# Fifth spike compare of the last output unit moved from the vector engine to the scalar engine as Relu plus Sign

A Trainium2 kernel in raw Bass, reviewed for correctness before it was run.

## The reference

~~~python
import numpy as np
import jax
import jax.numpy as jnp
def _softmax(x, axis=-1):
    return jax.nn.softmax(x, axis=axis)
def _gelu(x):
    return jax.nn.gelu(x, approximate=True)
def _silu(x):
    return jax.nn.silu(x)
def _sigmoid(x):
    return jax.nn.sigmoid(x)
def _layernorm(x, axis=-1, eps=1e-05):
    m = jnp.mean(x, axis=axis, keepdims=True)
    v = jnp.var(x, axis=axis, keepdims=True)
    return (x - m) / jnp.sqrt(v + eps)
def _scatter_add(tgt, idx, src, axis=0):
    return tgt.at[idx].add(src)
def _segment_sum(src, seg, n):
    return jax.ops.segment_sum(src, seg, n)
kernel_name = 'mk_flamingo_gated_d1_seqx_r2_d42bd2'
def setup_inputs(seed: int=0):
    np.random.seed(seed)
    _w = jnp.asarray
    def _rec_inputs():
        import jax
        import jax.numpy as jnp
        _rk = jax.random.key(seed)
        x = 0.001912 + 0.9994 * jax.random.normal(jax.random.fold_in(_rk, 1), (8, 224, 512), jnp.float32)
        _lenS = 224 - jax.random.randint(jax.random.fold_in(_rk, 7), (8,), 0, max(1, 224 // 4) + 1, jnp.int32)
        _lenS2 = 750 - jax.random.randint(jax.random.fold_in(_rk, 8), (8,), 0, max(1, 750 // 4) + 1, jnp.int32)
        _ctx_1024P = jax.random.normal(jax.random.fold_in(_rk, 11), (8, 16, 512), jnp.float32)
        _ctx_1024c = jax.random.dirichlet(jax.random.fold_in(_rk, 511), 0.3 * jnp.ones((16,), jnp.float32), (8, 750))
        _ctx_1024t = jnp.einsum('bsk,bkd->bsd', _ctx_1024c, _ctx_1024P)
        _ctx_1024t = _ctx_1024t * jax.lax.rsqrt(jnp.mean(jnp.square(_ctx_1024t)) + 1e-12) * 0.953939
        ctx_1024 = -0.000125008 + 0.999885 * (_ctx_1024t + 0.3 * jax.random.normal(jax.random.fold_in(_rk, 611), (8, 750, 512), jnp.float32))
        _g = jax.random.normal(jax.random.fold_in(_rk, 9001), (2, 1), jnp.float32)
        _g = jnp.sign(_g) * jnp.maximum(jnp.abs(_g), 1.0) + (_g == 0) * 1.0
        g_xattn = _g[0]
        g_ffn = _g[1]
        return (x, ctx_1024, g_xattn, g_ffn)
    x, ctx_1024, g_xattn, g_ffn = _rec_inputs()
    def _L0_xattn_setup():
        import jax, jax.numpy as jnp
        import numpy as np
        D_MODEL = 512
        D_HEAD = 64
        NHEADS = 8
        IN_DIM = D_HEAD * NHEADS
        EPS = 1e-05
        def layernorm(x, g, b):
            mu = jnp.mean(x, axis=-1, keepdims=True)
            var = jnp.var(x, axis=-1, keepdims=True)
            return (x - mu) * jax.lax.rsqrt(var + EPS) * g + b
        key = jax.random.key(seed)
        ks = jax.random.split(key, 8)
        B, M, L = (4, 4096, 64)
        x = jax.random.normal(ks[0], (B, M, D_MODEL), dtype=jnp.float32)
        latents = jax.random.normal(ks[1], (B, L, D_MODEL), dtype=jnp.float32)
        s = 1.0 / np.sqrt(D_MODEL)
        Wq = jax.random.normal(ks[2], (D_MODEL, IN_DIM), dtype=jnp.float32) * s
        Wkv = jax.random.normal(ks[3], (D_MODEL, 2 * IN_DIM), dtype=jnp.float32) * s
        Wout = jax.random.normal(ks[4], (IN_DIM, D_MODEL), dtype=jnp.float32) * (1.0 / np.sqrt(IN_DIM))
        gm = jnp.ones((D_MODEL,), jnp.float32)
        bm = jnp.zeros((D_MODEL,), jnp.float32)
        gl = jnp.ones((D_MODEL,), jnp.float32)
        bl = jnp.zeros((D_MODEL,), jnp.float32)
        return {'x': x, 'latents': latents, 'Wq': Wq, 'Wkv': Wkv, 'Wout': Wout, 'gm': gm, 'bm': bm, 'gl': gl, 'bl': bl}
    _L0_xattn_all = _L0_xattn_setup()
    _L0_xattn_in = {k: v for k, v in _L0_xattn_all.items() if k in ('Wq', 'Wkv', 'Wout', 'gm', 'bm', 'gl', 'bl')}
    del _L0_xattn_all
    def _L0_ffn_setup():
        import jax, jax.numpy as jnp
        import numpy as np
        import math
        BETA = 0.9
        THRESHOLD = 1.0
        NUM_STEPS = 5
        ALPHA = 2.0
        @jax.custom_vjp
        def spike_fn(u):
            return (u > 0).astype(u.dtype)
        def _spike_fwd(u):
            return (spike_fn(u), u)
        def _spike_bwd(u, g):
            s = jnp.pi / 2.0 * ALPHA * u
            return (g * (ALPHA / 2.0) / (1.0 + s * s),)
        spike_fn.defvjp(_spike_fwd, _spike_bwd)
        key = jax.random.key(seed)
        k1, k2, k3 = jax.random.split(key, 3)
        n_embd = 512
        x = jax.random.normal(k1, (4, 1024, n_embd), dtype=jnp.float32)
        W_fc = jax.random.normal(k2, (4 * n_embd, n_embd), dtype=jnp.float32) / math.sqrt(n_embd)
        W_proj = jax.random.normal(k3, (n_embd, 4 * n_embd), dtype=jnp.float32) / math.sqrt(4 * n_embd)
        return {'x': x, 'W_fc': W_fc, 'W_proj': W_proj}
    _L0_ffn_all = _L0_ffn_setup()
    _L0_ffn_in = {k: v for k, v in _L0_ffn_all.items() if k in ('W_fc', 'W_proj')}
    del _L0_ffn_all
    return {'x': x, 'ctx_1024': ctx_1024, 'g_xattn': g_xattn, 'g_ffn': g_ffn, 'L0_xattn_Wq': _L0_xattn_in['Wq'], 'L0_xattn_Wkv': _L0_xattn_in['Wkv'], 'L0_xattn_Wout': _L0_xattn_in['Wout'], 'L0_xattn_gm': _L0_xattn_in['gm'], 'L0_xattn_bm': _L0_xattn_in['bm'], 'L0_xattn_gl': _L0_xattn_in['gl'], 'L0_xattn_bl': _L0_xattn_in['bl'], 'L0_ffn_W_fc': _L0_ffn_in['W_fc'], 'L0_ffn_W_proj': _L0_ffn_in['W_proj']}
def reference(x, ctx_1024, g_xattn, g_ffn, L0_xattn_Wq, L0_xattn_Wkv, L0_xattn_Wout, L0_xattn_gm, L0_xattn_bm, L0_xattn_gl, L0_xattn_bl, L0_ffn_W_fc, L0_ffn_W_proj):
    import jax
    import jax.numpy as jnp
    def _L0_xattn_ref(x, latents, Wq, Wkv, Wout, gm, bm, gl, bl):
        import jax, jax.numpy as jnp
        import numpy as np
        D_MODEL = 512
        D_HEAD = 64
        NHEADS = 8
        IN_DIM = D_HEAD * NHEADS
        EPS = 1e-05
        def layernorm(x, g, b):
            mu = jnp.mean(x, axis=-1, keepdims=True)
            var = jnp.var(x, axis=-1, keepdims=True)
            return (x - mu) * jax.lax.rsqrt(var + EPS) * g + b
        scale = D_HEAD ** (-0.5)
        xn = layernorm(x, gm, bm)
        ln = layernorm(latents, gl, bl)
        q = ln @ Wq
        kv_input = jnp.concatenate([xn, ln], axis=-2)
        kv = kv_input @ Wkv
        k, v = jnp.split(kv, 2, axis=-1)
        def heads(t):
            B, S, _ = t.shape
            return t.reshape(B, S, NHEADS, D_HEAD).transpose(0, 2, 1, 3)
        q, k, v = (heads(q), heads(k), heads(v))
        q = q / scale
        sim = jnp.einsum('bhid,bhjd->bhij', q, k)
        sim = sim - jax.lax.stop_gradient(jnp.max(sim, axis=-1, keepdims=True))
        attn = jax.nn.softmax(sim, axis=-1)
        out = jnp.einsum('bhij,bhjd->bhid', attn, v)
        B, H, L, dh = out.shape
        out = out.transpose(0, 2, 1, 3).reshape(B, L, H * dh)
        return out @ Wout
    def _L0_ffn_ref(x, W_fc, W_proj):
        import jax, jax.numpy as jnp
        import numpy as np
        import math
        BETA = 0.9
        THRESHOLD = 1.0
        NUM_STEPS = 5
        ALPHA = 2.0
        @jax.custom_vjp
        def spike_fn(u):
            return (u > 0).astype(u.dtype)
        def _spike_fwd(u):
            return (spike_fn(u), u)
        def _spike_bwd(u, g):
            s = jnp.pi / 2.0 * ALPHA * u
            return (g * (ALPHA / 2.0) / (1.0 + s * s),)
        spike_fn.defvjp(_spike_fwd, _spike_bwd)
        h = jnp.square(jax.nn.relu(jnp.einsum('bsd,fd->bsf', x, W_fc)))
        y = jnp.einsum('bsf,df->bsd', h, W_proj)
        def step(mem, _):
            reset = jax.lax.stop_gradient(spike_fn(mem - THRESHOLD))
            mem_new = BETA * mem + y - reset * THRESHOLD
            spk = spike_fn(mem_new - THRESHOLD)
            return (mem_new, spk)
        mem0 = jnp.zeros_like(y)
        _, spks = jax.lax.scan(step, mem0, None, length=NUM_STEPS)
        return jnp.sum(spks, axis=0) / NUM_STEPS
    x = x + jnp.tanh(g_xattn[0]) * _L0_xattn_ref(ctx_1024, _layernorm(x, axis=-1), L0_xattn_Wq, L0_xattn_Wkv, L0_xattn_Wout, L0_xattn_gm, L0_xattn_bm, L0_xattn_gl, L0_xattn_bl)
    x = x + jnp.tanh(g_ffn[0]) * _L0_ffn_ref(_layernorm(x, axis=-1), L0_ffn_W_fc, L0_ffn_W_proj)
    return x
_drawn_inputs = setup_inputs
def setup_inputs(seed=0):
    import zlib
    import numpy as np
    out = dict(_drawn_inputs(seed))
    spreads = {'L0_xattn_gm': (1.0, 0.2),
     'L0_xattn_bm': (0.0, 0.1),
     'L0_xattn_gl': (1.0, 0.2),
     'L0_xattn_bl': (0.0, 0.1)}
    factors = {}
    for name, (base, spread) in spreads.items():
        noise = np.random.default_rng([zlib.crc32(name.encode()), seed]).standard_normal(out[name].shape)
        drawn = base * np.exp(spread * noise) if base else spread * noise
        out[name] = jnp.asarray(drawn.astype(out[name].dtype))
    for name, factor in factors.items():
        out[name] = (out[name] * factor).astype(out[name].dtype)
    return out
~~~

## The kernel before

This version passed the check below.

Parts that the change does not touch are left out, as marked.

~~~python
from contextlib import ExitStack
import numpy as np
import concourse.bass as bass
from concourse import mybir
F32 = mybir.dt.float32
F32R = mybir.dt.float32r
BF16 = mybir.dt.bfloat16
ALU = mybir.AluOpType
ACT = mybir.ActivationFunctionType
AX = mybir.AxisListType
P = 128
EPS = 1e-5
LOWEST = -3.0e38
BETA = 0.9
THRESHOLD = 1.0
STEPS = 5
def spike_levels():
    beta, threshold = np.float32(BETA), np.float32(THRESHOLD)
    def spikes(y):
        mem, n = np.float32(0.0), 0
        for _ in range(STEPS):
            reset = threshold if mem > threshold else np.float32(0.0)
# ... lines 23 to 25 left out
    levels = []
    for i in range(1, STEPS + 1):
        lo, hi = 0, int(np.float32(2.0 * THRESHOLD).view(np.uint32))
        while hi - lo > 1:
            mid = (lo + hi) // 2
            if spikes(np.uint32(mid).view(np.float32)) < i:
                lo = mid
            else:
# ... lines 34 to 36 left out
LEVELS = spike_levels()
def flamingo_block(nc, x, ctx_in, g_xattn, g_ffn, Wq, Wkv, Wout, gm, bm, gl, bl, WfcT, WprojT, out):
    B, L, D = x.shape
    T = ctx_in.shape[1]
    F = WfcT.shape[1]
    DH = 64
    HEADS = D // DH
    DC = D // P
    LT = L // 2
    CTX_TILES = 6
    CT = (T - 4 * P) // 2
    TILES = CTX_TILES + 2
    KEYS = T + L
    HALF = 512
    XO = 2
    XS = 8
    LINE = 16
    PAIRS = HEADS // 2
    SQ = 32
    QB = 2 * L // SQ
    QSCALE = float(DH) ** 0.5
    VOFF = 96
    HP = P // 2
    ROWS = [P] * 4 + [CT] * 2 + [LT] * 2
    AT = [sum(ROWS[:t]) for t in range(TILES)]
    OUT_ROWS = (P, L - P)
    XW = 1024
    STEPS_S = TILES // 2
    COPIES = 2 * STEPS_S
    FOLDS = 2 * (STEPS_S - 1)
    VF = 6
    VL = TILES - VF
    GROUP_AT = [0, 4 * P, KEYS]
    PASSES = ((0, 0), (0, 1), (1, 0))
    TG = 512
    GROUPS = -(-B * L // TG)
    LAST_TG = B * L - (GROUPS - 1) * TG
    FC = F // P
    assert 4 * P + 2 * CT == T and CT <= P and XS + KEYS + XO <= XW and HALF == 4 * P and D == 512
    assert 0 < LAST_TG <= TG // 2 and DC == 4 and LAST_TG % P == 0 and GROUPS == 4
    TOK = [TG, TG, LAST_TG, TG]
    NT = [n // P for n in TOK]
    T0 = [sum(NT[:g]) for g in range(GROUPS + 1)]
    FINAL = GROUPS - 1
    UNITS = [(0, 0, TG, 0), (1, 0, TG, 1), (2, 0, TG, 2), (3, 0, TG // 2, 3), (3, TG // 2, TG // 2, 0)]
    MOMENTS = [11, 11, 8]
    SMALL = TOK.index(LAST_TG)
    x_flat = x.rearrange("b l d -> (b l) d")
    out_flat = out.rearrange("b l d -> (b l) d")
    x1_dram = nc.dram_tensor("x1_scratch", (B * L, D), F32, kind="Internal").ap()
    keep = ExitStack()
    with keep:
        def sb(stack, name, shape, dt=F32):
            return stack.enter_context(nc.sbuf_tensor(name, shape, dt))
        def sem(name):
            return keep.enter_context(nc.semaphore(name))
# ... lines 93 to 103 left out
        rmax = sb(keep, "rmax", [P, QB])
        eps = sb(keep, "eps", [P, 3])
        nmu = sb(keep, "nmu", [P, TILES])
        nmr = sb(keep, "nmr", [P, TILES])
# ... lines 108 to 111 left out
        score = keep.enter_context(nc.psum_tensor("score", [P, 4, 512], F32))
        work = [keep.enter_context(nc.psum_tensor(f"work{i}", [P, 512], F32)) for i in range(2)]
        maxes = keep.enter_context(nc.psum_tensor("maxes", [P, 512], F32))
        heads_out = keep.enter_context(nc.psum_tensor("heads_out", [P, 512], F32))
# ... lines 116 to 139 left out
        zt = sb(bb, "zt", [P, 4, D])
        zT = sb(bb, "zT", [P, 2, DC, TG], F32R)
        wf = sb(bb, "wf", [P, 2, FC, DC * P], F32R)
        neuron = sb(bb, "neuron", [P, 2 * DC * TG])
        relu = sb(bb, "relu", [P, 2, TG])
        h32 = sb(bb, "h32", [P, 2, TG])
        hT = sb(bb, "hT", [P, 3, 2, TG], F32R)
        wp = sb(bb, "wp", [P, 2, FC, D], F32R)
        fin = sb(bb, "fin", [P, 4, D])
        spikes = sb(bb, "spikes", [P, DC * TG], BF16)
        ysmall = sb(bb, "ysmall", [P, DC * LAST_TG])
        bb.close()
        UPS = 6
        LAG = 2
        SLOTS = 8
        PIECES = [("up", j) for j in range(UPS)] + [("down", j) for j in range(UPS - LAG)]
# ... lines 156 to 158 left out
        AHEAD = 2 * UPS + 2
        def with_neurons(j):
            at = AHEAD + 2 * (j - UPS)
            return range(at, min(at + 2, len(PIECES)))
        EARLY = 4
        def lo_ready(n):
# ... lines 165 to 179 left out
        def h_part(g, j, part):
            return wf[:, part, j, :] if g == FINAL else hT[:, j % 3, part, 0:TOK[g]]
        FIRST = [(0, 0), (1, 0), (0, 1), (1, 1), (0, 2), (1, 2), (2, 0), (2, 1)]
        FIRST_FREE = {(0, 2): 2, (1, 2): 3, (2, 1): 5}
        FIRST_SHIFTS = [(0, 0), (1, 0), (0, 2), (1, 2), (2, 0)]
        LATE_SHIFTS = [(2, 2), (3, 0), (3, 2)]
# ... lines 186 to 254 left out
        mxT_mm = sem("mxT_mm")
        qmax_done = sem("qmax_done")
        mxb_mm = sem("mxb_mm")
        sub_done = sem("sub_done")
        exp_done = sem("exp_done")
        dchain = sem("dchain")
        dsum_done = sem("dsum_done")
        last_sum = sem("last_sum")
        pv_mm = sem("pv_mm")
        pv_done = sem("pv_done")
        rden_done = sem("rden_done")
        on_done = sem("on_done")
        ohi_done = sem("ohi_done")
        o_done = sem("o_done")
        wo_mm = sem("wo_mm")
        x1_done = [sem(f"x1_done{i}") for i in range(2)]
        res_in = [sem(f"res_in{i}") for i in range(2)]
        x1_out = [sem(f"x1_out{i}") for i in range(2)]
        fw_in = [sem(f"fw_in{i}") for i in range(SLOTS)]
        fw_hi = sem("fw_hi")
        fw_lo = sem("fw_lo")
        fw_lo_early = sem("fw_lo_early")
        zt_in = sem("zt_in")
        fin_in = sem("fin_in")
        g_bn = sem("g_bn")
        g_mv = sem("g_mv")
        g_ve = sem("g_ve")
        g_rstd = sem("g_rstd")
        g_root = sem("g_root")
        z_done = sem("z_done")
        zt_mm = sem("zt_mm")
        z_hi = sem("z_hi")
        z_lo = sem("z_lo")
        up_mm = sem("up_mm")
        relu_done = sem("relu_done")
        h_done = sem("h_done")
        h_hi = sem("h_hi")
        h_lo = sem("h_lo")
        down_mm = sem("down_mm")
        y_mm = sem("y_mm")
        y_done = sem("y_done")
        lif = sem("lif")
        spk_done = sem("spk_done")
        step_spk = sem("step_spk")
        spkT_mm = sem("spkT_mm")
        fin_done = sem("fin_done")
        fin_out = sem("fin_out")
        block = keep.enter_context(nc.Block())
        def tile_src(b, t):
            if t < CTX_TILES:
                return ctx_in[b, AT[t]:AT[t] + ROWS[t], :]
            return x[b, (t - CTX_TILES) * LT:(t - CTX_TILES + 1) * LT, :]
        EVEN = 112
        def first_tiles(lo, hi):
            return ctx_in[0, AT[lo]:AT[hi], :].rearrange("(t r) d -> r t d", r=ROWS[lo])
        LN_ACT = (0, 2, 5, 7)
        LN_POOL = (1, 3, 4, 6)
        bm_columns = gain[:, 1, :].rearrange("p (k o) -> p k o", o=1).to_broadcast([P, DC, P - LT])
        end_columns = gain[:, 1::2, :].rearrange("p v k -> p k v")
        ENDS = (slice(XS - XO, XS), slice(XS + KEYS, XS + KEYS + XO))
        NA = B
        staged = [vals[:, (i % 2) * DC:(i % 2 + 1) * DC, :] for i in range(4)]
        LIF_OPS = 2 * (STEPS - 1)
        def step_spikes(u):
            n = UNITS[u][2]
            place = ysmall[:, :] if u % 2 == 0 else h32[:, :, :].rearrange("p a t -> p (a t)")
            return place[:, 0:2 * n].bitcast(BF16).rearrange("p (k t) -> p k t", k=4)
        @block.sync
        def _(sp):
            def load_tile(b, t):
                sp.dma_start(xin[0:ROWS[t], t, :], tile_src(b, t)).then_inc(x_in[t], 16)
            def load_residual(b, i):
                n = OUT_ROWS[i]
                sp.dma_start(xres[0:n, i, :], x[b, i * P:i * P + n, :]).then_inc(res_in[i], 16)
            def refill(b):
                for g in range(2):
                    sp.wait_ge(tr_done, b * 2 * DC + (g + 1) * DC)
                    for t in range(4 * g, 4 * g + 4):
                        load_tile(b + 1, t)
            def residual(b, last):
                for i in range(2):
                    sp.wait_ge(x1_done[i], b + 2)
                    n = OUT_ROWS[i]
                    rows = x1_dram.rearrange("(b r) d -> b r d", b=B)[b, i * P:i * P + n, :]
                    sp.dma_start(rows, xres[0:n, i, :]).then_inc(x1_out[i], 16)
                    sp.wait_ge(x1_out[i], b * 16 + 16)
                    if not last:
# ... lines 342 to 383 left out
            def store_units():
                cut = (DC - 1) * P
                rows = group_rows(out_flat, FINAL)
                sp.wait_ge(fin_done, T0[FINAL] + DC - 1)
                for i in range(2):
                    two = slice(2 * i, 2 * i + 2)
                    sp.dma_start(rows[:, two, 0:cut], fin[:, two, 0:cut]).then_inc(fin_out, 16)
                for i, part in enumerate((slice(0, 2), slice(2, 3), slice(3, 4))):
                    sp.wait_ge(fin_done, T0[FINAL] + DC + i)
                    sp.dma_start(rows[:, part, cut:D], fin[:, part, cut:D]).then_inc(fin_out, 16)
            def load_piece(n):
# ... lines 395 to 410 left out
            load_fin(0)
            for n in range(SLOTS + 10, len(PIECES)):
                load_piece(n)
            sp.wait_ge(zt_mm, T0[1])
            load_z(1)
            for g in range(1, GROUPS):
                if g < FINAL:
                    sp.wait_ge(zt_mm, T0[g + 1])
                    load_z(g + 1)
# ... lines 420 to 425 left out
        def _(pe):
            def product(bank, lhs, rhs, chunks, passes=PASSES):
                n = 0
                for i, j in passes:
                    for k in range(chunks):
                        mm = pe.matmul(bank, lhs(i, k), rhs(j, k), start=(n == 0),
                                       stop=(n == len(passes) * chunks - 1))
                        n += 1
                return mm
# ... lines 435 to 528 left out
            def totals(b, p, bank=heads_out):
# ... lines 530 to 536 left out
                mm.then_inc(pv_done, 1)
            def out_projection(b, *parts, bank=work, behind=None):
                for i in parts:
                    if i == 0:
                        pe.wait_ge(o_done, b * PAIRS + PAIRS)
                    if behind is not None:
                        done, n = behind
                        pe.wait_ge(done, n + i)
# ... lines 545 to 547 left out
            def group_transpose(g, i):
# ... lines 549 to 552 left out
                mm.then_inc(zt_mm, 1)
            def up(g, j, lo=0, hi=len(PASSES)):
                n = TOK[g]
                if lo > 0:
# ... lines 557 to 564 left out
                for m in range(lo, hi):
                    w, a_ = PASSES[m]
                    for k in range(DC):
                        mm = pe.matmul(up_bank(j)[:, 0:n], wf[:, w, j, k * P:(k + 1) * P], zT[:, a_, k, 0:n],
                                       start=(m == 0 and k == 0), stop=(m == len(PASSES) - 1 and k == DC - 1))
                if hi == len(PASSES):
                    mm.then_inc(up_mm, 1)
            def down(g, j, ds=range(DC)):
                n = TOK[g]
                pe.wait_ge(h_lo, g * FC + (j + 1))
                if j == 0 and ds[0] == 0:
                    pe.wait_ge(y_done, g * DC)
                pe.wait_ge(*lo_ready(PIECES.index(("down", j))))
                for d in ds:
# ... lines 579 to 801 left out
            def last_down(at, n, bank, backs):
                if bank == 0:
                    pe.wait_ge(y_done, FINAL * DC + 1)
                d = DC - 1
                for j in range(FC):
                    for m, (w, a_) in enumerate(PASSES):
                        mm = pe.matmul(score[:, bank, 0:n], wp[:, w, j, d * P:(d + 1) * P],
                                       h_part(FINAL, j, a_)[:, at:at + n],
                                       start=(j == 0 and m == 0), stop=(j == FC - 1 and m == 2))
                    if j == FC - 1:
# ... lines 812 to 815 left out
            def spikes_back(g, *tiles):
                n = TOK[g]
                pe.wait_ge(spk_done, g * 2 + 2)
                if g == FINAL - 1:
                    pe.wait_ge(z_lo, T0[GROUPS])
                for i in tiles:
# ... lines 822 to 824 left out
                    for k in range(DC):
                        mm = pe.transpose(bank[:, k * P:(k + 1) * P], spikes[:, k * n + i * P:k * n + (i + 1) * P],
                                          ident_b[:, :])
                    mm.then_inc(spkT_mm, 1)
            def unit_back(u):
                d, at, n, _ = UNITS[u]
                pe.wait_ge(spk_done, FINAL * 2 + (u + 1))
                pe.wait_ge(fin_done, T0[FINAL] + u - 1)
                last = spikes[:, d * TG + at:d * TG + at + n]
                bank = spike_bank(T0[FINAL] + u) if u == 0 else (maxes, heads_out)[(T0[FINAL] + u) % 2]
                if u > 0:
                    pe.wait_ge(step_spk, 4 * u)
# ... lines 837 to 845 left out
            def last_back():
                u = DC
                d, at, n, _ = UNITS[u]
                last = spikes[:, d * TG + at:d * TG + at + n]
                pe.wait_ge(fin_done, T0[FINAL] + u - 1)
                for k in range(5):
                    if k < 4:
                        pe.wait_ge(step_spk, 4 * (u - 1) + k + 1)
                    else:
                        pe.wait_ge(spk_done, FINAL * 2 + (u + 1))
                    for i, bank in enumerate(last_banks):
                        tile = slice(i * P, (i + 1) * P)
# ... lines 858 to 892 left out
            def final_group():
# ... lines 894 to 910 left out
                for j in range(FC):
                    down(3, j, (2,))
                    if j == 4:
                        unit_back(0)
                last_down(0, TG // 2, 3, backs=((1, 6),))
                last_down(TG // 2, TG // 2, 0, backs=((2, 5), (3, 12)))
                last_back()
            first_group()
# ... lines 919 to 922 left out
        def _(act):
# ... lines 924 to 938 left out
            def kq_hi_parts(b, c, *us, first=False):
# ... lines 940 to 942 left out
                for u in us:
# ... lines 944 to 953 left out
                    if u == 0:
                        act.activation(kst[:, s, 0, 0:half], bank[:, ends:ends + half], ACT.Identity,
                                       bias=shift[:, 0, c, 0:1]).then_inc(kq_hi, 1)
                    elif u == 1:
                        act.activation(kst[:, s, 0, half:T], bank[:, 0:T - half], ACT.Identity,
                                       bias=shift[:, 0, c, 0:1])
                        act.activation(kst[:, s, 0, T:KEYS], bank[:, T - half:KEYS - half], ACT.Identity,
                                       bias=shift[:, 0, c, 1:2]).then_inc(kq_hi, 1)
                    else:
                        act.activation(qst[:, s, 0, :], bank[:, 0:L], ACT.Identity,
                                       bias=shift[:, 1, c, 1:2]).then_inc(kq_hi, 1)
            def variances(b, g):
                act.wait_ge(mv_done, b * TILES + 4 * (g + 1))
                act.activation(nmu[:, 4 * g:4 * g + 4], mv[:, 4 * g:4 * g + 4, 0], ACT.Copy, scale=-1.0)
                if g == 0:
                    act.activation(ve[:, 0:4], mv[:, 0:4, 1], ACT.Identity, bias=eps[:, 0:1]).then_inc(ve_done, 1)
                else:
                    act.activation(ve[:, 4:6], mv[:, 4:6, 1], ACT.Identity, bias=eps[:, 0:1])
                    act.activation(ve[:, 6:8], mv[:, 6:8, 1], ACT.Identity, bias=eps[:, 1:2],
                                   scale=1.0 + EPS).then_inc(ve_done, 1)
            def layer_norm(b, g, lo=0, hi=4):
                act.wait_ge(rstd_done, (b - 1) * 2 + (g + 1))
                for t in range(4 * g + lo, 4 * g + hi):
                    r = ROWS[t]
                    act.activation(xin[0:r, t, :], xin[0:r, t, :], ACT.Identity, bias=nmr[0:r, t:t + 1],
                                   scale=rstd[0:r, t:t + 1]).then_inc(ln_done, 1)
            def copy_values(b, *ts):
# ... lines 981 to 998 left out
            def heads_hi(b, p):
                act.wait_ge(on_done, b * PAIRS + (p + 1))
                act.wait_ge(wo_mm, b * 2)
                act.activation(oT[:, 0, p, 0:L], on32[:, :], ACT.Identity,
                               bias=shift[:, 2, p, 0:1]).then_inc(ohi_done, 1)
            def group_hi(g, *tiles):
                for i in tiles:
# ... lines 1006 to 1013 left out
            def group_variances(g):
                act.wait_ge(g_mv, T0[g + 1])
                act.activation(nmu[:, 0:4], mv[:, 0:4, 0], ACT.Copy, scale=-1.0)
                act.activation(ve[:, 0:4], mv[:, 0:4, 1], ACT.Identity, bias=eps[:, 0:1]).then_inc(g_ve, 1)
            def group_norm(g):
                act.wait_ge(g_rstd, g + 1)
                for i in range(NT[g]):
                    act.activation(zt[:, i, :], zt[:, i, :], ACT.Identity, bias=nmr[:, i:i + 1],
                                   scale=rstd[:, i:i + 1]).then_inc(z_done, 1)
            def relus(g, *js):
                n = TOK[g]
                for j in js:
# ... lines 1026 to 1028 left out
                    else:
                        act.wait_ge(h_hi, g * FC + (j - 1))
                    act.activation(relu[:, j % 2, 0:n], up_bank(j)[:, 0:n], ACT.Relu).then_inc(relu_done, 1)
            def squares(g, j):
                n = TOK[g]
                act.wait_ge(relu_done, g * FC + (j + 1))
                act.wait_ge(h_lo, g * FC + max(j - 1, 0))
                act.activation(h32[:, j % 2, 0:n], relu[:, j % 2, 0:n], ACT.Square).then_inc(h_done, 1)
                if g < FINAL and j < 3:
                    act.wait_ge(y_mm, g * DC)
                elif g < FINAL:
                    act.wait_ge(down_mm, g * (FC - 1) + (j - 2))
                act.activation(h_part(g, j, 0), relu[:, j % 2, 0:n], ACT.Square).then_inc(h_hi, 1)
            def last_batch(b):
                copy_values(b, 3)
# ... lines 1044 to 1177 left out
            def first_norm(t):
                r = ROWS[t]
                act.wait_ge(first_rstd, t // 2 + 1)
                act.activation(xin[0:r, t, :], xin[0:r, t, :], ACT.Identity, bias=nmr[0:r, t:t + 1],
                               scale=rstd[0:r, t:t + 1]).then_inc(ln_act, 1)
            for i, v in enumerate((gm, bm, gl, bl)):
# ... lines 1184 to 1229 left out
            act.activation(shift[:, 2, :, 0:1], heads_out[:, :].rearrange("p (c r) -> p c r", c=DC)[:, :, LT:LT + 1],
                           ACT.Copy).then_inc(v_shift, 1)
            copy_values(0, 1)
            copy_scores(0, 1, 0, 1, first=True)
            copy_values(0, 2)
            exponentials(0, 0)
            copy_scores(0, 1, 2, 3, first=True)
            act.wait_ge(v_shift, 1)
            batch(0, first=True)
            with act.Fori(1, NA - 1) as b:
                batch(b)
            last_batch(NA - 1)
            def take_y(g):
                n = TOK[g]
                if g != SMALL:
                    act.wait_ge(spk_done, g * 2)
                act.wait_ge(*lo_ready(len(PIECES) - 1))
                for d in range(DC):
                    act.wait_ge(y_mm, g * DC + (d + 1))
                    act.activation(y_at(g)[:, d * n:(d + 1) * n], score[:, d, 0:n], ACT.Copy).then_inc(y_done, 1)
            def group(g):
                for j in range(UPS if g == 0 else 0, FC):
                    relus(g, j)
                    if g == 0:
                        split_weights(*with_neurons(j)[:1])
                    squares(g, j)
                    if g == 0:
                        split_weights(*with_neurons(j)[1:])
                    if j == MOMENTS[g] + 1:
                        group_variances(g + 1)
                    if j == MOMENTS[g] + 3:
                        group_norm(g + 1)
                group_hi(g + 1, *range(NT[g + 1]))
                take_y(g)
            def final_group():
                for j in range(FC):
                    relus(FINAL, j)
                    squares(FINAL, j)
                act.wait_ge(spk_done, FINAL * 2)
                for u, (d, at, n, bank) in enumerate(UNITS):
                    y = neuron[:, d * TG + at:d * TG + at + n]
                    act.wait_ge(y_mm, FINAL * DC + (u + 1))
                    act.activation(y, score[:, bank, 0:n], ACT.Copy).then_inc(y_done, 1)
            for g in range(FINAL):
                group(g)
            final_group()
        @block.vector
        def _(dve):
            def folds(b, p, *steps):
                n = (b * PAIRS + p) * FOLDS
                for k in steps:
                    dve.wait_ge(s_copied, (b * PAIRS + p) * COPIES + (2 * k + 2))
                    r = ROWS[2 * k]
                    for e in range(2):
                        other = probs[0:r, (2 * p + e) % 4, 0:2 * L] if k == 1 else top[0:r, e, :]
                        if k > 1:
                            dve.wait_ge(top_done, n + (2 * k - 3 + e))
                        dve.tensor_tensor(top[0:r, e, :], score[0:r, 2 * (k % 2) + e, 0:2 * L], other,
                                          ALU.max).then_inc(top_done, 1)
            def maxima(b, p):
                n = b * PAIRS + p
                squares = maxes[:, 0:2 * L]
                dve.wait_ge(top_done, n * FOLDS + FOLDS)
                dve.tensor_tensor(top[:, :, 0:L], top[:, :, 0:L], top[:, :, L:2 * L], ALU.max).then_inc(mx_done, 1)
                dve.wait_ge(mx_done, n + 1)
                dve.transpose(squares.rearrange("p (e l) -> p e l", e=2), top[:, :, 0:L]).then_inc(mxs_done, 1)
                dve.wait_ge(mxs_done, n + 1)
                dve.tensor_reduce(rmax[:, :], squares.rearrange("p (j a) -> p j a", a=SQ), AX.X,
                                  ALU.max).then_inc(rmax_done, 1)
            def query_maxima(b, p):
                dve.wait_ge(mxT_mm, b * PAIRS + (p + 1))
                four = maxes[0:QB, 0:P].rearrange("p (o i a) -> p o a i", o=1, a=SQ).to_broadcast([QB, P // SQ, SQ, P // SQ])
                dve.tensor_reduce(qmax[0:QB, :].rearrange("p (o a) -> p o a", a=SQ), four, AX.X,
                                  ALU.max).then_inc(qmax_done, 1)
            def row_maxima(b, p):
                dve.wait_ge(mxb_mm, b * PAIRS + (p + 1))
                row = maxes[:, 2 * L:2 * L + QB].rearrange("p (j o) -> p j o", o=1).to_broadcast([P, QB, SQ])
                dve.transpose(maxes[:, 0:2 * L].rearrange("p (j a) -> p j a", a=SQ), row).then_inc(mrow_done, 1)
            def subtract(b, h):
                if h % 2 == 0:
                    row_maxima(b, h // 2)
                    dve.wait_ge(mrow_done, b * PAIRS + (h // 2 + 1))
                e = h % 2
                v = probs[:, h % 4, :].rearrange("p (t l) -> p t l", t=TILES)
                row = maxes[:, e * L:(e + 1) * L].rearrange("p (o l) -> p o l", o=1)
                dve.tensor_tensor(v, v, row.to_broadcast([P, TILES, L]), ALU.subtract).then_inc(sub_done, 1)
            def kq_lo_parts(b, c, *us, first=False):
# ... lines 1317 to 1372 left out
            def first_statistics(i):
# ... lines 1374 to 1384 left out
                dve.wait_ge(mv_done, ts[-1] + 1)
                dve.tensor_scalar(nmu[:, two], mv[:, two, 0], -1.0, None, ALU.mult)
                if i < 3:
                    dve.tensor_scalar(ve[:, two], mv[:, two, 1], EPS, None, ALU.add).then_inc(first_ve, 1)
                else:
                    dve.tensor_scalar(ve[:, two], mv[:, two, 1], 1.0 + EPS, EPS * EPS, ALU.mult,
# ... lines 1391 to 1538 left out
                if first:
                    first_turn(b)
                else:
                    turn(b)
                folds(b, 3, 2)
                kq_lo_parts(b + 1, 0, 2)
                folds(b, 3, 3)
                maxima(b, 3)
                kq_lo_parts(b + 1, 1, 0)
                heads_lo(b, 1)
                query_maxima(b, 3)
                kq_lo_parts(b + 1, 1, 1, 2)
                subtract(b, 6)
                subtract(b, 7)
                folds(b + 1, 0, 1)
                normalise(b, 2)
                if ahead:
                    statistics(b + 2, 0)
                folds(b + 1, 0, 2)
                kq_lo_parts(b + 1, 2, 0)
                heads_lo(b, 2)
                kq_lo_parts(b + 1, 2, 1)
                folds(b + 1, 0, 3)
                maxima(b + 1, 0)
                if ahead:
                    statistics(b + 2, 1)
                query_maxima(b + 1, 0)
                normalise(b, 3)
                subtract(b + 1, 0)
                folds(b + 1, 1, 1)
                heads_lo(b, 3)
                subtract(b + 1, 1)
                folds(b + 1, 1, 2, 3)
            def split_lo(i, w, *ks):
                for k in ks:
                    dve.wait_ge(w_hi, i * DC + (k + 1))
                    dve.scalar_tensor_tensor(w[:, 1, k, :], staged[i][:, k, :], QSCALE if i == 1 else 1.0,
                                             w[:, 0, k, :].bitcast(F32), ALU.mult, ALU.subtract).then_inc(w_lo[i], 1)
            dve.memset(ones[:, :], 1.0).then_inc(const_ready, 1)
            dve.memset(halfneg[:, :], -0.5).then_inc(const_ready, 1)
            dve.memset(mv[:, :, :], 1.0).then_inc(const_ready, 1)
            dve.memset(qmax[:, :], 0.0)
            dve.memset(eps[:, 0:1], EPS)
            dve.memset(eps[:, 1:2], EPS * EPS).then_inc(const_ready, 1)
            dve.wait_ge(const_ready, 4)
            for i in range(2):
                dve.tensor_copy(tick[:, 1 + i:2 + i], halfneg[:, 0:1]).then_inc(x1_done[i], 1)
            first_statistics(0)
            first_statistics(1)
            split_lo(0, wk, 0, 1)
            dve.wait_ge(gain_ready, 1)
            for i, end in enumerate(ENDS):
                dve.wait_ge(ends_hi, i + 1)
                dve.tensor_tensor(xT[:, 1, :, end], end_columns, xT[:, 0, :, end].bitcast(F32), ALU.subtract)
            dve.tensor_tensor(dshift[:, :], gain[:, 3, :], gain[:, 1, :], ALU.subtract).then_inc(dshift_done, 1)
            first_statistics(2)
            first_statistics(3)
            lo_chunks(0, 0)
            split_lo(1, wq, 0, 1, 2)
            lo_chunks(0, 1)
            kq_lo_parts(0, 0, 0, first=True)
            split_lo(1, wq, 3)
            kq_lo_parts(0, 1, 0, first=True)
            dve.wait_ge(shift_hi, 2)
            dve.tensor_tensor(offsets[:, 1, :, LT:P], bm_columns, offsets[:, 0, :, LT:P].bitcast(F32), ALU.subtract)
            dve.wait_ge(dshift_done, 1)
            dve.tensor_tensor(offsets[:, 1, :, 0:LT], dshift[:, :].rearrange("p (k o) -> p k o", o=1)
                              .to_broadcast([P, DC, LT]), offsets[:, 0, :, 0:LT].bitcast(F32),
                              ALU.subtract).then_inc(dshift_done, 1)
            kq_lo_parts(0, 0, 1, first=True)
            kq_lo_parts(0, 1, 1, first=True)
            kq_lo_parts(0, 0, 2, first=True)
            kq_lo_parts(0, 1, 2, first=True)
            folds(0, 0, 1)
            folds(0, 0, 2, 3)
            kq_lo_parts(0, 2, 0, first=True)
            maxima(0, 0)
            kq_lo_parts(0, 2, 1, first=True)
            query_maxima(0, 0)
            subtract(0, 0)
            folds(0, 1, 1)
            subtract(0, 1)
            dve.wait_ge(gate_half, 1)
            dve.tensor_scalar(gate[:, 1:2], gate[:, 1:2], 1.0 / STEPS, None, ALU.mult).then_inc(gate_ready, 1)
            folds(0, 1, 2, 3)
            dve.wait_ge(gate_ready, 1)
            dve.wait_ge(v_row, 1)
            dve.wait_ge(v_shift, 1)
            batch(0, first=True)
            with dve.Fori(1, NA - 2) as b:
                batch(b)
            batch(NA - 2, ahead=False)
            last_batch(NA - 1)
            def neuron_step(g, u, k):
                if g < FINAL:
                    n = DC * TOK[g] // 2
                    at = u * n
                else:
                    d, off, n, _ = UNITS[u]
                    at = d * TG + off
                y = y_at(g)[:, at:at + n]
                s = spikes[:, at:at + n]
                if u == 0 and k == 0:
                    dve.wait_ge(spkT_mm, T0[g])
                if k == 0:
                    dve.wait_ge(y_done, g * DC + ((u + 1) * (DC // 2) if g < FINAL else u + 1))
                dve.wait_ge(lif, g * LIF_OPS + (STEPS - 1) * u + k)
                if u > 0 and k == 0:
                    dve.wait_ge(spk_done, g * 2 + u)
                if k == 0:
                    ins = dve.tensor_scalar(s, y, LEVELS[0], None, ALU.is_gt)
                else:
                    ins = dve.scalar_tensor_tensor(s, y, LEVELS[k], s, ALU.is_gt, ALU.add)
                ins.then_inc(spk_done if k == STEPS - 1 else lif, 1)
            def unit_steps(u):
                d, off, n, _ = UNITS[u]
                at = d * TG + off
                y = neuron[:, at:at + n]
                dve.wait_ge(y_done, FINAL * DC + (u + 1))
                for k in range(STEPS - 1):
                    dve.tensor_scalar(step_spikes(u)[:, k, :], y, LEVELS[k], None, ALU.is_gt).then_inc(step_spk, 1)
                dve.tensor_scalar(spikes[:, at:at + n], y, LEVELS[STEPS - 1], None, ALU.is_gt).then_inc(spk_done, 1)
            def neuron_steps(g, lo, hi):
                for n in range(lo, hi):
                    neuron_step(g, n // STEPS, n % STEPS)
            def finish(g, *tiles):
                dve.wait_ge(fin_in, g * 16 + 16)
                for i in tiles:
                    dve.wait_ge(spkT_mm, T0[g] + (i + 1))
                    dve.scalar_tensor_tensor(fin[:, i, :], spike_bank(T0[g] + i), gate[:, 1:2], fin[:, i, :], ALU.mult,
                                             ALU.add).then_inc(fin_done, 1)
            def finish_last():
                for i, bank in enumerate(last_banks):
                    dve.wait_ge(spkT_mm, T0[FINAL] + DC + 1 + i)
                    f = fin[:, NT[FINAL] - 2 + i, (DC - 1) * P:D]
                    dve.scalar_tensor_tensor(f, bank[:, 0:P], gate[:, 1:2], f, ALU.mult, ALU.add).then_inc(fin_done, 1)
            def finish_unit(u):
                d, at, n, _ = UNITS[u]
                dve.wait_ge(fin_in, FINAL * 16 + 16)
                dve.wait_ge(spkT_mm, T0[FINAL] + (u + 1))
                f = fin[:, at // P:(at + n) // P, d * P:(d + 1) * P]
                bank = spike_bank(T0[FINAL] + u) if u == 0 else (maxes, heads_out)[(T0[FINAL] + u) % 2]
                dve.scalar_tensor_tensor(f, bank[:, 0:n].rearrange("p (i r) -> p i r", r=P),
                                         gate[:, 1:2], f, ALU.mult, ALU.add).then_inc(fin_done, 1)
            def first_group():
                for j in range(UPS, FC):
                    h_lo_part(0, j)
                    split_weights(*with_neurons(j))
                    if j == MOMENTS[0]:
                        group_moments(1)
                group_lo(1, *range(NT[1]))
            def second_group():
                for j in range(FC):
                    h_lo_part(1, j)
                    if j < 12:
                        neuron_steps(0, 10 * j // 12, 10 * (j + 1) // 12)
                    if j == MOMENTS[1]:
                        group_moments(2)
                    if j == 13:
                        finish(0, 0, 1)
                    if j == 14:
                        finish(0, 2, 3)
                group_lo(2, *range(NT[2]))
            def third_group():
                for j in range(FC):
# ... lines 1704 to 1709 left out
            def final_group():
                for j in range(FC):
# ... lines 1712 to 1716 left out
                    if j == 14:
                        finish(2, 0, 1)
                neuron_steps(3, 0, STEPS)
                unit_steps(1)
                finish_unit(0)
# ... lines 1722 to 1820 left out
_ORDER = ["x", "ctx_1024", "g_xattn", "g_ffn", "L0_xattn_Wq", "L0_xattn_Wkv", "L0_xattn_Wout", "L0_xattn_gm",
          "L0_xattn_bm", "L0_xattn_gl", "L0_xattn_bl", "L0_ffn_W_fc", "L0_ffn_W_proj"]
def kernel(**inputs):
# ... lines 1824 to 1836 left out
    for name in _ORDER:
        a = laid_out(name)
        arrays[f"in_{name}"] = a
        args.append(nc.dram_tensor(f"in_{name}", a.shape, mb.dt.from_np(a.dtype), kind="ExternalInput").ap())
    shape = np.asarray(inputs["x"]).shape
    args.append(nc.dram_tensor("out", shape, mb.dt.float32, kind="ExternalOutput").ap())
# ... lines 1843 to 1846 left out
~~~

## The change

The tail of the final feed-forward group is a chain of threshold compares on the vector engine, followed by the transposes that bring the spikes back. The change takes the highest-level compare of the last unit off that chain and gives it to the scalar engine, which has just copied the unit's `y` out of PSUM and is otherwise idle. The compare `y > LEVELS[4]` becomes `Relu(y - LEVELS[4])` into the free `relu` buffer, then `Sign` into the bf16 `spikes` slice. The negated level sits in a spare column of `eps`, and `spk_done` still reaches the value that the tensor engine waits for.

~~~diff
--- before.py
+++ after.py
@@ -294,8 +294,9 @@
         y_mm = sem("y_mm")
         y_done = sem("y_done")
         lif = sem("lif")
         spk_done = sem("spk_done")
+        over = sem("over")
         step_spk = sem("step_spk")
         spkT_mm = sem("spkT_mm")
         fin_done = sem("fin_done")
         fin_out = sem("fin_out")
@@ -1269,8 +1270,13 @@
                 for u, (d, at, n, bank) in enumerate(UNITS):
                     y = neuron[:, d * TG + at:d * TG + at + n]
                     act.wait_ge(y_mm, FINAL * DC + (u + 1))
                     act.activation(y, score[:, bank, 0:n], ACT.Copy).then_inc(y_done, 1)
+                act.wait_ge(y_done, FINAL * DC + len(UNITS))
+                act.activation(relu[:, 0, 0:n], y, ACT.Relu, bias=eps[:, 2:3]).then_inc(over, 1)
+                act.wait_ge(over, 1)
+                act.wait_ge(spk_done, FINAL * 2 + len(UNITS) - 1)
+                act.activation(spikes[:, d * TG + at:d * TG + at + n], relu[:, 0, 0:n], ACT.Sign).then_inc(spk_done, 1)
             for g in range(FINAL):
                 group(g)
             final_group()
         @block.vector
@@ -1578,8 +1584,9 @@
             dve.memset(halfneg[:, :], -0.5).then_inc(const_ready, 1)
             dve.memset(mv[:, :, :], 1.0).then_inc(const_ready, 1)
             dve.memset(qmax[:, :], 0.0)
             dve.memset(eps[:, 0:1], EPS)
+            dve.memset(eps[:, 2:3], -LEVELS[STEPS - 1])
             dve.memset(eps[:, 1:2], EPS * EPS).then_inc(const_ready, 1)
             dve.wait_ge(const_ready, 4)
             for i in range(2):
                 dve.tensor_copy(tick[:, 1 + i:2 + i], halfneg[:, 0:1]).then_inc(x1_done[i], 1)
@@ -1656,9 +1663,10 @@
                 y = neuron[:, at:at + n]
                 dve.wait_ge(y_done, FINAL * DC + (u + 1))
                 for k in range(STEPS - 1):
                     dve.tensor_scalar(step_spikes(u)[:, k, :], y, LEVELS[k], None, ALU.is_gt).then_inc(step_spk, 1)
-                dve.tensor_scalar(spikes[:, at:at + n], y, LEVELS[STEPS - 1], None, ALU.is_gt).then_inc(spk_done, 1)
+                if u < len(UNITS) - 1:
+                    dve.tensor_scalar(spikes[:, at:at + n], y, LEVELS[STEPS - 1], None, ALU.is_gt).then_inc(spk_done, 1)
             def neuron_steps(g, lo, hi):
                 for n in range(lo, hi):
                     neuron_step(g, n // STEPS, n % STEPS)
             def finish(g, *tiles):
~~~

## The check

The check is the build for the chip, then a run in the instruction-level simulator with its race detector on. The run must end, and the outputs must be finite and agree with the reference within bounds. The ways it can end:

A. it passes
B. a data race: two accesses to the same memory (SBUF, PSUM or DRAM) that nothing orders, a PSUM bank conflict among them
C. a semaphore race: a wait that different increments can meet, or an increment or clear that is not ordered with a wait and can change what the wait sees
D. deadlock or hang: instructions wait on each other for ever, whether the build finds the cycle, the simulator stops, or the run times out
E. NaN or inf turns up in an output or on the way
F. wrong values: finite, but they differ from the reference by more than the check allows
G. a read of memory that was never written or still holds another tile's data, or an access out of bounds
H. the build refuses the kernel: no space, an operand or instruction that the hardware rules do not allow, or a check of the builder such as low-precision accumulation
I. the chip stops the program with an error

## The review, before the run

**Values after the loop.** The new lines use the loop variables left by the last trip, `UNITS[4] = (3, 256, 256, 0)`. So `d=3`, `at=256`, `n=256`, and `y` is `neuron[:, 1792:2048]`. The target is `spikes[:, 1792:2048]`, the slice that `last_back` reads as `last`. Shapes agree, and `relu[:, 0, 0:256]` fits in TG = 512.

**spk_done.** Groups 0 to 2 give 6. In the final group `neuron_steps(3, 0, STEPS)` gives 7 and `unit_steps(1..3)` give 8, 9 and 10. The guard `if u < len(UNITS) - 1` removes only the vector increment for u=4. ACT waits for `FINAL * 2 + len(UNITS) - 1` = 10 before its increment makes 11. `last_back` waits for `FINAL * 2 + (u + 1)` = 11 with u = 4. Two engines now increment this semaphore, but ACT's increment follows all ten of the vector engine's. No wait for 7 to 10 can be met by it.

**Deadlock.** ACT finishes all five copies before its new waits, so no `y_done` is withheld. Value 10 needs `unit_steps(3)`, hence `y_done` 16, which is already given. `unit_back(3)` inside the second `last_down` needs only 10. Nothing before `last_back` needs 11.

**y.** ACT's own copy is ordered by `act.wait_ge(y_done, FINAL * DC + len(UNITS))`, 12 + 5 = 17, and the increments come to exactly that. The vector engine only reads the same slice for its four compares, so the two are reads side by side.

**relu.** The visible readers are ACT's squares. The last use of slot 0 is `squares(FINAL, 14)`. ACT has since passed `y_mm` 17. The tensor engine reaches that only after `h_lo` 64, whose producer subtracts the part signalled by `h_hi`. The overwrite is therefore ordered. `over` orders the Relu write before the Sign read and is used once.

**spikes.** Columns 1792 to 2047 were last written for group 1 and read by its transposes. The vector engine waits `spkT_mm >= T0[3]` in `neuron_step(3, 0, 0)` before its spk_done 7, so ACT's wait for 10 carries that order. Unit 3 writes 1536 to 1791, which is disjoint.

**PSUM and step buffers.** The new ACT instructions touch only SBUF. `last_back` still waits for `step_spk` 13 to 16 for the first four planes and the same `fin_done`, so its bank ordering is unchanged. Only the fifth plane comes from ACT.

**eps column 2.** `eps` already has shape `[P, 3]`, so the access is in bounds. The memset precedes the signalled `eps[:, 1:2]` memset on the same engine, just as `eps[:, 0:1]` does. ACT reads it long after many vector-engine signals. An unseen second user of column 2 would break this. None is visible: the statistics read columns 0 and 1 only.

**Numerics.** `LEVELS[4]` is about 1.084, the largest fp32 value giving fewer than five spikes. The Trainium skill page "ScalarE: Activation LUTs" says the affine is one fused multiply-add with a single rounding. With scale 1, the result is positive exactly when `y > LEVELS[4]`, and the smallest difference near 1.084 is far above subnormal range. Relu gives exact zero otherwise. Sign must map 0 to 0 and positive values to 1, both exact in bf16. The same page lists relu and sign in the 1-ULP budget class.

**Least trusted place.** The column `eps[:, 2:3]`, whose other uses in omitted code cannot be ruled out directly; Sign at zero comes next. Neither shows a contradiction in the visible code.

A 0.87, B 0.04, C 0.02, D 0.02, E 0.005, F 0.02, G 0.005, H 0.015, I 0.005.

Forecast: A

## The result

The version passed the check.

## An earlier try

An earlier version of this change failed with a data race:

~~~text
PsumBankConflict: PSUM bank conflict (core 0): Activation READ(score) and the earlier DVE READ(score) both use PSUM bank 1, partitions 0-31, and nothing orders them: the earlier instruction is DVE instruction #1130 and engine Activation is only synchronized with DVE instructions through #1124. Two engines may not access one 2048-byte PSUM bank within the same 32-partition quadrant at the same time, reads included and whether or not their bytes overlap (here partitions 0-127 on DVE and 0-127 on Activation): the bank is one single-ported RAM per partition and the hardware does not arbitrate. On trn2 the NEFF runs to completion and NRT reports TRAINIUM_NC_ERROR_TYPE_PSUM_COLLISION (NRT_EXEC_COMPLETED_WITH_ERR, code 1004), a colliding read can return corrupted data and a colliding Activation or DVE write is mostly dropped; measured for every pairing of a PE write, an Activation read or write and a DVE read or write in one block, clean across quadrants and across banks. Order the two with a semaphore wait, or put them on different banks. (neuron-cc's scheduler fences such pairs, in a pass concourse does not run; Tile serializes the accesses to each PSUM bank.)
[cut]
~~~

From that version to this one:

~~~diff
--- before.py
+++ after.py
@@ -289,18 +289,19 @@
         relu_done = sem("relu_done")
         h_done = sem("h_done")
         h_hi = sem("h_hi")
         h_lo = sem("h_lo")
         down_mm = sem("down_mm")
         y_mm = sem("y_mm")
         y_done = sem("y_done")
         lif = sem("lif")
         spk_done = sem("spk_done")
+        over = sem("over")
         step_spk = sem("step_spk")
         spkT_mm = sem("spkT_mm")
         fin_done = sem("fin_done")
         fin_out = sem("fin_out")
         block = keep.enter_context(nc.Block())
         def tile_src(b, t):
             if t < CTX_TILES:
                 return ctx_in[b, AT[t]:AT[t] + ROWS[t], :]
             return x[b, (t - CTX_TILES) * LT:(t - CTX_TILES + 1) * LT, :]
@@ -1264,18 +1265,23 @@
             def final_group():
                 for j in range(FC):
                     relus(FINAL, j)
                     squares(FINAL, j)
                 act.wait_ge(spk_done, FINAL * 2)
                 for u, (d, at, n, bank) in enumerate(UNITS):
                     y = neuron[:, d * TG + at:d * TG + at + n]
                     act.wait_ge(y_mm, FINAL * DC + (u + 1))
                     act.activation(y, score[:, bank, 0:n], ACT.Copy).then_inc(y_done, 1)
+                act.wait_ge(y_done, FINAL * DC + len(UNITS))
+                act.activation(relu[:, 0, 0:n], y, ACT.Relu, bias=eps[:, 2:3]).then_inc(over, 1)
+                act.wait_ge(over, 1)
+                act.wait_ge(spk_done, FINAL * 2 + len(UNITS) - 1)
+                act.activation(spikes[:, d * TG + at:d * TG + at + n], relu[:, 0, 0:n], ACT.Sign).then_inc(spk_done, 1)
             for g in range(FINAL):
                 group(g)
             final_group()
         @block.vector
         def _(dve):
             def folds(b, p, *steps):
                 n = (b * PAIRS + p) * FOLDS
                 for k in steps:
                     dve.wait_ge(s_copied, (b * PAIRS + p) * COPIES + (2 * k + 2))
@@ -1573,18 +1579,19 @@
                 for k in ks:
                     dve.wait_ge(w_hi, i * DC + (k + 1))
                     dve.scalar_tensor_tensor(w[:, 1, k, :], staged[i][:, k, :], QSCALE if i == 1 else 1.0,
                                              w[:, 0, k, :].bitcast(F32), ALU.mult, ALU.subtract).then_inc(w_lo[i], 1)
             dve.memset(ones[:, :], 1.0).then_inc(const_ready, 1)
             dve.memset(halfneg[:, :], -0.5).then_inc(const_ready, 1)
             dve.memset(mv[:, :, :], 1.0).then_inc(const_ready, 1)
             dve.memset(qmax[:, :], 0.0)
             dve.memset(eps[:, 0:1], EPS)
+            dve.memset(eps[:, 2:3], -LEVELS[STEPS - 1])
             dve.memset(eps[:, 1:2], EPS * EPS).then_inc(const_ready, 1)
             dve.wait_ge(const_ready, 4)
             for i in range(2):
                 dve.tensor_copy(tick[:, 1 + i:2 + i], halfneg[:, 0:1]).then_inc(x1_done[i], 1)
             first_statistics(0)
             first_statistics(1)
             split_lo(0, wk, 0, 1)
             dve.wait_ge(gain_ready, 1)
             for i, end in enumerate(ENDS):
@@ -1645,28 +1652,26 @@
                 dve.wait_ge(lif, g * LIF_OPS + (STEPS - 1) * u + k)
                 if u > 0 and k == 0:
                     dve.wait_ge(spk_done, g * 2 + u)
                 if k == 0:
                     ins = dve.tensor_scalar(s, y, LEVELS[0], None, ALU.is_gt)
                 else:
                     ins = dve.scalar_tensor_tensor(s, y, LEVELS[k], s, ALU.is_gt, ALU.add)
                 ins.then_inc(spk_done if k == STEPS - 1 else lif, 1)
             def unit_steps(u):
-                d, off, n, bank = UNITS[u]
+                d, off, n, _ = UNITS[u]
                 at = d * TG + off
                 y = neuron[:, at:at + n]
-                dve.wait_ge(y_mm, FINAL * DC + (u + 1))
-                dve.tensor_scalar(step_spikes(u)[:, 0, :], score[:, bank, 0:n], LEVELS[0], None,
-                                  ALU.is_gt).then_inc(step_spk, 1)
                 dve.wait_ge(y_done, FINAL * DC + (u + 1))
-                for k in range(1, STEPS - 1):
+                for k in range(STEPS - 1):
                     dve.tensor_scalar(step_spikes(u)[:, k, :], y, LEVELS[k], None, ALU.is_gt).then_inc(step_spk, 1)
-                dve.tensor_scalar(spikes[:, at:at + n], y, LEVELS[STEPS - 1], None, ALU.is_gt).then_inc(spk_done, 1)
+                if u < len(UNITS) - 1:
+                    dve.tensor_scalar(spikes[:, at:at + n], y, LEVELS[STEPS - 1], None, ALU.is_gt).then_inc(spk_done, 1)
             def neuron_steps(g, lo, hi):
                 for n in range(lo, hi):
                     neuron_step(g, n // STEPS, n % STEPS)
             def finish(g, *tiles):
                 dve.wait_ge(fin_in, g * 16 + 16)
                 for i in tiles:
                     dve.wait_ge(spkT_mm, T0[g] + (i + 1))
                     dve.scalar_tensor_tensor(fin[:, i, :], spike_bank(T0[g] + i), gate[:, 1:2], fin[:, i, :], ALU.mult,
                                              ALU.add).then_inc(fin_done, 1)
~~~

## Which parts matter

Each of these was run through the same check:

- the change without its part at lines 1273 to 1273 (from `for g in range(FINAL):`) of the kernel before: deadlocked ("DeadlockException: Deadlock detected! / simulate(): machine quiescent with 11 timeline(s) still parked — deadlock: /   core 0 I-279: parked on SemWait { wait: SyncWait { sync_type: semaphore, id: 226, ant_name: Some("fin_done"), wait_mode: sem_ge_imm, wait_value: Some(15), wait_reg: None }, receive_overhead_ns: 0 }")
- the change without its part at lines 1660 to 1660 (from `dve.tensor_scalar(spikes[:, at:at + n], y, LEVELS[STEPS - 1], None, AL`) of the kernel before: failed with a data race ("RaceCondition: Single-core race (core 0) / WRITE(spikes) without proper synchronization with prior op WRITE(spikes) which is DVE instruction #1154, but this WRITE is only synchronized with DVE instructions through #1147. / Prior Instruction I-7639 : DVE TensorScalarPtr out=[dt.bfloat16@spikes_set+1792:[[2048, 128], [1, 256]]] in=[dt.float32@neuron_set+1792:[[4096, 128], [1, 256]], 1.0839784145355225] op0=AluOpType.is_gt reverse0=False op1=AluOpType.bypass reverse1=False apply_transpose=False is_tensor_scalar_addr=False is_scalar_tensor_tensor=False is_te")

## Why

The result is a pass. The new work has four risky places: the count on `spk_done`, the writer of the last `spikes` slice, the source of `y`, and the value of the compare.

**Count on `spk_done`.** Groups 0 to 2 give 6. `neuron_steps(3, 0, STEPS)` gives 7, and `unit_steps(1)` to `unit_steps(3)` give 8, 9 and 10. The guard `if u < len(UNITS) - 1:` removes the vector engine's eleventh increment, and the `ACT.Sign` instruction supplies it.

The run without the scalar-engine part shows that the new increment is needed. In code order, `last_back` on the tensor engine waits for `FINAL * 2 + (u + 1)` = 11 at `k` = 4. After it, `finish_last` on the vector engine waits for `spkT_mm` 15, and the store on the sync queue waits for `fin_done` 15. Without the Sign instruction nothing ever adds the eleventh increment. The tool names the `fin_done` wait for 15. That fits, because units 0 to 3 bring `fin_done` to 14. The parked waits at 11 and at `spkT_mm` 15 are read from the code; the tool text printed does not list them.

**One writer of `spikes[:, 1792:2048]`.** After the loop the variables hold `UNITS[4]`, so `d * TG + at` is 3 · 512 + 256 = 1792. The run without the guard keeps the vector engine's fifth compare and fails with a race of WRITE against WRITE on `spikes_set+1792`, 256 columns, with the immediate 1.0839784. The scalar engine's wait for 10 does not cover a compare that would come after it. With the guard, the vector engine does not write these columns after group 1.

The earlier transposes of these columns are also behind the write. The scalar engine has already waited for `spk_done` 6, and group 2's first neuron step waited for `spkT_mm` at T0[2] = 8, which covers groups 0 and 1.

**Source of `y`.** The earlier try let the vector engine read `score[:, bank, 0:n]` after `y_mm`, while the scalar engine copied `score` after the same semaphore. Both only read, and the simulator still refused the pair on one PSUM bank. In this version `unit_steps` waits on `y_done` and reads only `neuron` in SBUF. The new Relu reads `neuron` too, after `act.wait_ge(y_done, FINAL * DC + len(UNITS))`, which is 12 + 5 = 17 and counts every copy. Relu and the vector engine's four compares both read that slice, which is allowed in SBUF.

**Scratch and constant.** `over` goes to 1 once and orders the write of `relu[:, 0, 0:n]` before its read by Sign. `eps` already had three columns, and column 2 is filled before the last of the four memsets that signal `const_ready`. As far as the printed lines show, leaving out the memset of column 2 would make Relu read unwritten bytes (not run).

**Value.** With scale 1 and bias `-LEVELS[STEPS - 1]`, Relu is positive exactly when `y` exceeds the level. Sign turns that into 1 or 0, exact in bf16. A Sign that did not give 0 at 0 would spoil every element below the level in two tiles. The pass speaks against that in the simulator.

**Not settled.** No run dropped the wait for 10, the wait on `over` or the wait for `y_done` 17 alone. The wait for 10 may be implied already: `backs=((2, 5), (3, 12))` suggests that the tensor engine passes `unit_back(3)`, which needs 10, before it finishes the last product. The lines that use `backs` are left out.

## On a chip

The pass leaves open whether the scalar engine's own Relu and Sign tables give an exact 0 and 1 around the level, and whether Sign costs a table switch in this tail. The Trainium skill, page "ScalarE: Activation LUTs", puts both in the 1-ULP class, gives about 2.66 µs for a switch to another set, and says a function missing from the active set writes wrong results without a fault, which the compiler's inserted load normally prevents. No chip run is shown.

## The review in hindsight

The forecast was right. The deciding step was the count: "ACT waits for `FINAL * 2 + len(UNITS) - 1` = 10 before its increment makes 11", together with "removes only the vector increment for u=4". The two runs with a part left out confirm both halves, one with a deadlock and one with a write race at column 1792.

One support was weaker than it read. "whose producer subtracts the part signalled by `h_hi`" describes lines that are left out and was stated as fact. "so ACT's wait for 10 carries that order" is true but not needed for the old transposes: the existing `act.wait_ge(spk_done, FINAL * 2)` and the wait on `spkT_mm` at T0[2] already give it.

The review did not discuss why `unit_steps` reads `neuron` and not `score`, which is where the earlier try failed; the kernel before already read `neuron` there, so the change left it as it was.

## What to carry to other kernels

When one step of a chain moves to another engine, recount its semaphore as a pair: the old increment must go and the new one must come. The runs here show a deadlock when only the first is done and a write race when only the second is. Also check where each engine reads its input: two engines reading one PSUM bank in the same 32-partition quadrant with nothing to order them is a conflict even though neither writes, while two reads of the copy in SBUF do not conflict in this way, though each engine must still wait for the copy.
